# Moving the per-edge row addition of the fast path from the Vector engine into PSUM accumulation on the Tensor engine, with the semaphores that go with it

A Trainium2 kernel in raw Bass, reviewed for correctness before it was run.

## The reference

~~~python
import numpy as np
import jax
import jax.numpy as jnp
def _softmax(x, axis=-1):
    return jax.nn.softmax(x, axis=axis)
def _gelu(x):
    return jax.nn.gelu(x, approximate=True)
def _silu(x):
    return jax.nn.silu(x)
def _sigmoid(x):
    return jax.nn.sigmoid(x)
def _layernorm(x, axis=-1, eps=1e-05):
    m = jnp.mean(x, axis=axis, keepdims=True)
    v = jnp.var(x, axis=axis, keepdims=True)
    return (x - m) / jnp.sqrt(v + eps)
def _scatter_add(tgt, idx, src, axis=0):
    return tgt.at[idx].add(src)
def _segment_sum(src, seg, n):
    return jax.ops.segment_sum(src, seg, n)
kernel_name = 'mk_gnn_preln_d1_gnn_r8_ac0864'
def setup_inputs(seed: int=0):
    np.random.seed(seed)
    _w = jnp.asarray
    def _rec_inputs():
        import jax
        import jax.numpy as jnp
        _gk = jax.random.key(seed)
        x = -0.0005121 + 1.001 * jax.random.normal(jax.random.fold_in(_gk, 1), (12500, 64), jnp.float32)
        src = jax.random.randint(jax.random.fold_in(_gk, 2), (200000,), 0, 12500, jnp.int32)
        dst = jnp.minimum((12500 * jax.random.uniform(jax.random.fold_in(_gk, 3), (200000,)) ** 2.0).astype(jnp.int32), 99999)
        _o = jnp.argsort(dst, stable=True)
        src = src[_o]
        dst = dst[_o]
        return (x, src, dst)
    x, src, dst = _rec_inputs()
    def _L0_gnn_setup():
        import jax, jax.numpy as jnp
        import numpy as np
        N_NODES = 6250
        N_EDGES = 100000
        D_FEAT = 64
        D_HID = 128
        key = jax.random.key(seed)
        k_hid, k_w1, k_w2, k_src, k_dst = jax.random.split(key, 5)
        hid = jax.random.normal(k_hid, (N_NODES, D_FEAT), dtype=jnp.float32)
        W1 = jax.random.normal(k_w1, (2 * D_FEAT, D_HID), dtype=jnp.float32) * (1.0 / np.sqrt(2 * D_FEAT))
        b1 = jnp.zeros((D_HID,), dtype=jnp.float32)
        W2 = jax.random.normal(k_w2, (D_HID, D_FEAT), dtype=jnp.float32) * (1.0 / np.sqrt(D_HID))
        b2 = jnp.zeros((D_FEAT,), dtype=jnp.float32)
        src_idx = jax.random.randint(k_src, (N_EDGES,), 0, N_NODES, dtype=jnp.int64 if jax.config.jax_enable_x64 else jnp.int32)
        dst_idx = jax.random.randint(k_dst, (N_EDGES,), 0, N_NODES, dtype=jnp.int64 if jax.config.jax_enable_x64 else jnp.int32)
        return {'hid': hid, 'W1': W1, 'b1': b1, 'W2': W2, 'b2': b2, 'src_idx': src_idx, 'dst_idx': dst_idx}
    _L0_gnn_all = _L0_gnn_setup()
    _L0_gnn_in = {k: v for k, v in _L0_gnn_all.items() if k in ('W1', 'b1', 'W2', 'b2')}
    del _L0_gnn_all
    return {'x': x, 'src': src, 'dst': dst, 'L0_gnn_W1': _L0_gnn_in['W1'], 'L0_gnn_b1': _L0_gnn_in['b1'], 'L0_gnn_W2': _L0_gnn_in['W2'], 'L0_gnn_b2': _L0_gnn_in['b2']}
def reference(x, src, dst, L0_gnn_W1, L0_gnn_b1, L0_gnn_W2, L0_gnn_b2):
    import jax
    import jax.numpy as jnp
    def _L0_gnn_ref(hid, W1, b1, W2, b2, src_idx, dst_idx):
        import jax, jax.numpy as jnp
        import numpy as np
        N_NODES = 6250
        N_EDGES = 100000
        D_FEAT = 64
        D_HID = 128
        n_nodes = hid.shape[0]
        e = jnp.concatenate([hid[src_idx], hid[dst_idx]], axis=1)
        m = jax.nn.relu(e @ W1 + b1) @ W2 + b2
        s = jax.ops.segment_sum(m, dst_idx, num_segments=n_nodes)
        cnt = jax.ops.segment_sum(jnp.ones((m.shape[0],), dtype=m.dtype), dst_idx, num_segments=n_nodes)
        return s / jnp.maximum(cnt, 1.0)[:, None]
    h = jnp.maximum(_layernorm(x, axis=-1), 0.0)
    x = x + _L0_gnn_ref(h, L0_gnn_W1, L0_gnn_b1, L0_gnn_W2, L0_gnn_b2, src, dst)
    return x
_drawn_inputs = setup_inputs
def setup_inputs(seed=0):
    import zlib
    import numpy as np
    out = dict(_drawn_inputs(seed))
    spreads = {'L0_gnn_b1': (0.0, 0.1), 'L0_gnn_b2': (0.0, 0.1)}
    factors = {}
    for name, (base, spread) in spreads.items():
        noise = np.random.default_rng([zlib.crc32(name.encode()), seed]).standard_normal(out[name].shape)
        drawn = base * np.exp(spread * noise) if base else spread * noise
        out[name] = jnp.asarray(drawn.astype(out[name].dtype))
    for name, factor in factors.items():
        out[name] = (out[name] * factor).astype(out[name].dtype)
    return out
~~~

## The kernel before

This version passed the check below.

Parts that the change does not touch are left out, as marked.

~~~python
from contextlib import ExitStack
import concourse.bass as bass
from concourse import mybir
F32 = mybir.dt.float32
BF16 = mybir.dt.bfloat16
I32 = mybir.dt.int32
ALU = mybir.AluOpType
ACT = mybir.ActivationFunctionType
AX = mybir.AxisListType
NODES, FEAT, HID, EDGES = 12500, 64, 128, 200000
EPS = 1e-5
NP = 125
NT = NODES // NP
PAIRS = NT // 2
SPLIT = 112
UNIT = 4
UNITS = -(-PAIRS // UNIT)
LOADS = (0, 1, 3, 6, 9, UNITS)
STAGES, HS = 4, 2
WIN = 128
QE = 512
QUADS = -(-EDGES // QE)
FULL = EDGES // QE
REST = EDGES - FULL * QE
CHUNKS = -(-EDGES // 128)
QT = -(-QUADS // 128)
RAW, RAW_A = 10, 6
RAW_AFTER = {3: 1, 4: 3, 5: 5, 6: 7, 7: 9, 8: 11, 9: 12}
RING = 36
WINDOWS = 8
MEMBERS = 4
FAR = 255.0
PAD = 65535
MOST = NODES // WIN + 2
ACOLS = 12800
BT = 4
BATCHES = NT // BT
LATE = 4
RISE = NODES / (EDGES / QE) ** 2
# ... lines 40 to 46 left out
MEAN_AT = [min(last_quad(b) + 3, QUADS + 2) for b in range(BATCHES)]
STORES = (0, 4, 8, 12, 16, 20, 23, 24, BATCHES)
def gnn_kernel(nc, x, src, dst, W1, b1, W2, b2, out):
    p_table = nc.dram_tensor("p_table", [NODES, HID], F32).ap()
    q_table = nc.dram_tensor("q_table", [NODES + WIN, HID], F32).ap()
    ctx = ExitStack()
    with ctx:
        def sb(name, shape, dt=F32):
            return ctx.enter_context(nc.sbuf_tensor(name, shape, dt))
        def sem(name):
            return ctx.enter_context(nc.semaphore(name))
        def sems(names):
            return [sem(n) for n in names.split()]
        ident = sb("ident", [128, 128])
# ... lines 61 to 81 left out
        NE = QT * QE
        ZERO_DVE, ZERO_ACT = (2 * NE, 2 * NE + 3800), (2 * NE + 3800, 2 * NE + 6600)
# ... lines 84 to 103 left out
        P_AT, UNIT_COLS = RAW * 512, 2 * UNIT * HID
        HT_AT = RING * 512 - PAIRS * NP
        RAW_AT = HT_AT - 4 * RAW * FEAT
        HT_SLOT, RAW_SLOT = HT_AT // 512, RAW_AT // 512
        p_stage = [slots[0:NP, P_AT + k * UNIT_COLS:P_AT + (k + 1) * UNIT_COLS] for k in range(STAGES)]
        ht = slots[:, HT_AT:HT_AT + PAIRS * NP].rearrange("p (b n) -> p b n", n=NP)
        raw_h = slots[:, RAW_AT:RAW_AT + 4 * RAW * FEAT].rearrange("p (j f) -> p j f", f=FEAT)
        raw_t = sb("raw_t", [128, 2, 2, 128])
        spans_i = raw_t[0:1, :, :, :].rearrange("o n k e -> o (n k e)").bitcast(I32)
        work = sb("work", [128, STAGES * UNIT_COLS])
        q_stage = [work[0:NP, k * UNIT_COLS:(k + 1) * UNIT_COLS] for k in range(STAGES)]
        qw = work[:, 0:1024].rearrange("p (k h) -> p k h", k=WINDOWS)
        member = work[:, 1024:3072].rearrange("p (k c w) -> p k c w", k=MEMBERS, c=4)
        spreads = [work[:, 3072:3584], work[:, 3584:4096], raw_t[:, :, :, :].rearrange("p n k e -> p (n k e)")]
        windows_of = member[0:1, 1, :, :].rearrange("o c w -> o (c w)").bitcast(I32)
        bank = [ctx.enter_context(nc.psum_tensor(f"bank{i}", [128, 512], F32)) for i in range(8)]
        z_bank, u_bank, row_bank = [bank[0], bank[1], bank[5]], bank[2:4], bank[4]
        o = bank[7][0:NP, WIN:WIN + BT * (FEAT + 1)].rearrange("p (t f) -> p t f", t=BT)
        v_bank = bank[6][0:FEAT + 1, 0:WIN]
        columns_p = bank[7][:, 0:WIN]
        h_bank, rows_bank = bank[0:2], (bank[2:4], bank[4:6])
        idents, consts, pads, w1_zero, eps_there, zeroed, ident16_done, ones_done, fold_done = sems(
            "idents consts pads w1_zero eps_there zeroed ident16_done ones_done fold_done")
        w_in, b1_in, w2_in, b2_in, idx_in, src_in, dst_in, q_pad = sems(
            "w_in b1_in w2_in b2_in idx_in src_in dst_in q_pad")
        x_in = [sem(f"x_in{n}") for n in range(len(LOADS) - 1)]
        stats_done, two_done, diff_done, var_done, sq_done, m2_done, std_done, rstd_done, shift_done = sems(
            "stats_done two_done diff_done var_done sq_done m2_done std_done rstd_done shift_done")
        h_done, ht_psum, ht_done, p_psum, q_psum, p_staged, q_staged = sems(
            "h_done ht_psum ht_done p_psum q_psum p_staged q_staged")
        p_out, q_out = ([sem(f"{table}_out{k}") for k in range(STAGES)] for table in "pq")
        raw_in = sems("raw_in_a raw_in_b")
        raw_h_done, raw_psum, raw_turned, raw_p_psum, raw_p_done = sems(
            "raw_h_done raw_psum raw_turned raw_p_psum raw_p_done")
        src_cast, src_psum, src_table, dst_cast, dst_psum, dst_table, row_table = sems(
            "src_cast src_psum src_table dst_cast dst_psum dst_table row_table")
        low_done, high_done, real_done, span_done, limit_done, early_done, worst_done, base_psum, base_done, windows, \
            span_psum, span_done_i, worst_done_i, widest_done = sems(
                "low_done high_done real_done span_done limit_done early_done worst_done base_psum base_done windows "
                "span_psum span_done_i worst_done_i widest_done")
        v_zero, columns_done = sems("v_zero columns_done")
        gathered = [sem(f"gathered{k}") for k in range(RING)]
        window_in = [sem(f"window_in{k}") for k in range(WINDOWS)]
        row_done, spread_done, zq_done, z_done, r_done, u_psum, u_copied, v_psum, v_done = sems(
            "row_done spread_done zq_done z_done r_done u_psum u_copied v_psum v_done")
        o_psum, most_done, inverse_done, mean_done, out_done = sems("o_psum most_done inverse_done mean_done out_done")
        windows_shifted, windows_counted, rows_in, rows_used, w_loaded, m_made, m_turned, m_spread, q_spread, z_made, \
            r_made, u_made, u_moved, v_made, item_done, all_added = sems(
                "windows_shifted windows_counted rows_in rows_used w_loaded m_made m_turned m_spread q_spread z_made "
                "r_made u_made u_moved v_made item_done all_added")
        block = ctx.enter_context(nc.Block())
        x_v = x.rearrange("(b p j) f -> p b (j f)", p=NP, j=2)
        out_v = out.rearrange("(b p j) f -> p b (j f)", p=NP, j=2)
        p_v = p_table.rearrange("(b p j) h -> p b (j h)", p=NP, j=2)
        q_v = q_table[0:NODES, :].rearrange("(b p j) h -> p b (j h)", p=NP, j=2)
        def pairs(tiles):
            return tiles.rearrange("p (b j) f -> p b (j f)", j=2)
        def columns_of(table, t):
            return table[:, 512 * t:512 * (t + 1)].rearrange("e (q c) -> e c q", c=4)
        def tile_of(b):
            return b[:, :].rearrange("e (c q) -> e c q", c=4)
        def edges_of(table, t):
            if t == 0:
                return table[:, t, :].rearrange("q (e c) -> q c e", c=4)
            return table[:, t, :].rearrange("q (c e) -> q c e", c=4)
        def chunks_of(n):
            return CHUNKS - 4 * n if n == QUADS - 1 else 4
        def unit_pairs(u):
            return min(UNIT, PAIRS - UNIT * u)
# ... lines 173 to 176 left out
        def all_out(k):
            return 32 * len(range(k, UNITS, STAGES))
        def slot(n):
            return n % RING
        def rows_landed(n):
            return 64 * (n // RING - (slot(n) < RAW)) + 16 * chunks_of(n)
        def first_nodes(eng, n):
            _, nodes = nc.values_load_multi_w_load_instructions(
# ... lines 185 to 197 left out
        def first_rows_in(eng):
            eng.wait_ge(raw_p_done, RAW)
            for k in range(RAW, RING):
                eng.wait_ge(gathered[k], 64)
        def items(eng, per_quad, per_window, after=None):
            count_items = eng.alloc_register("items")
# ... lines 204 to 216 left out
        def _(sp):
# ... lines 218 to 226 left out
            sp.dma_start(idx_raw[:, :].rearrange("p (n c) -> p n c", c=4),
                         src[0:RAW * QE].rearrange("(n p c) -> p n c", p=128, c=4)).then_inc(idx_in, 16)
            for n, (u, to) in enumerate(zip(LOADS, LOADS[1:])):
                b = slice(UNIT * u, min(UNIT * to, PAIRS))
                tiles = pairs(xs[:, 2 * b.start:2 * b.stop, :])
                sp.dma_start(tiles[0:SPLIT], x_v[0:SPLIT, b, :]).then_inc(x_in[n], 16)
                sp.dma_start(tiles[SPLIT:NP], x_v[SPLIT:NP, b, :]).then_inc(x_in[n], 16)
            sp.wait_ge(pads, 1)
            load_edges(src, src_i, src_in)
            def store_units(table, stage, staged, stored):
                for u in range(UNITS):
                    b = slice(UNIT * u, UNIT * u + unit_pairs(u))
                    rows = stage[u % STAGES].rearrange("p (b h) -> p b h", h=2 * HID)[:, 0:unit_pairs(u), :]
                    sp.wait_ge(staged, banks_to(u + 1))
                    sp.dma_start(table[0:SPLIT, b, :], rows[0:SPLIT]).then_inc(stored[u % STAGES], 16)
                    sp.dma_start(table[SPLIT:NP, b, :], rows[SPLIT:NP]).then_inc(stored[u % STAGES], 16)
            store_units(p_v, p_stage, p_staged, p_out)
            sp.wait_ge(pads, 2)
            load_edges(dst, dst_i, dst_in)
            sp.wait_ge(zeroed, 1)
            sp.dma_start(q_table[NODES:NODES + WIN, :], zeros[0:WIN, :]).then_inc(q_pad, 16)
            store_units(q_v, q_stage, q_staged, q_out)
            for k in range(STAGES):
                sp.wait_ge(q_out[k], all_out(k))
            sp.wait_ge(q_pad, 16)
            sp.wait_ge(windows, 1)
            def store_means(k):
                b, to = STORES[k], STORES[k + 1]
                tiles, s = pairs(xs[:, BT * b:BT * to, :]), slice(BT * b // 2, BT * to // 2)
                sp.wait_ge(mean_done, to)
                sp.dma_start(out_v[0:SPLIT, s, :], tiles[0:SPLIT]).then_inc(out_done, 16)
                sp.dma_start(out_v[SPLIT:NP, s, :], tiles[SPLIT:NP]).then_inc(out_done, 16)
            def fast():
                stores = 0
                for n in range(QUADS):
                    k = n % WINDOWS
                    if n >= WINDOWS:
                        sp.wait_ge(zq_done, n - WINDOWS + 1)
                    if n % 8 == 0:
                        firsts = first_nodes(sp, n)
                    sp.dma_start(qw[:, k, :], q_table[bass.ds(firsts[n % 8], WIN), :]).then_inc(window_in[k], 16)
                    if n == MEAN_AT[STORES[stores + 1] - 1] + WINDOWS + 3:
                        store_means(stores)
                        stores += 1
                while stores < len(STORES) - 1:
                    store_means(stores)
                    stores += 1
            def general():
                def load_general(n, j, m):
                    low_n = sp.value_load(base_i[0:1, bass.ds(n, 1)], min_val=0, max_val=NODES - 1)
                    at = window_start(sp, low_n, j)
                    sp.wait_ge(item_done, m)
                    sp.dma_start(qw[:, 0, :], q_table[bass.ds(at, WIN), :]).then_inc(w_loaded, 16)
                items(sp, None, load_general)
                for k in range(len(STORES) - 1):
                    store_means(k)
            if_one_window(sp, fast, general)
            sp.wait_ge(out_done, 32 * (len(STORES) - 1))
        @block.gpsimd
        def _(pool):
            nc.gpsimd.memset(ident[:, :], 0.0).then_inc(idents, 1)
            pool.wait_ge(idents, 1)
            nc.gpsimd.affine_select(out=ident[:, :], in_=ident[:, :], compare_op=ALU.not_equal, fill=1.0,
                                    base=0, pattern=[[-1, 128]], channel_multiplier=1).then_inc(idents, 1)
            nc.gpsimd.iota(columns[:, :], pattern=[[1, WIN]], base=0, channel_multiplier=0,
                           allow_small_or_imprecise_dtypes=True).then_inc(consts, 1)
            nc.gpsimd.iota(rows_f[:, :], pattern=[[0, 1]], base=0, channel_multiplier=1,
                           allow_small_or_imprecise_dtypes=True).then_inc(consts, 1)
            nc.gpsimd.iota(shift[:, :], pattern=[[WIN, MOST]], base=0, channel_multiplier=0,
                           allow_small_or_imprecise_dtypes=True).then_inc(consts, 1)
            pool.wait_ge(idx_in, 16)
            for n in range(RAW):
                if n in RAW_AFTER:
                    pool.wait_ge(ht_done, RAW_AFTER[n])
# ... lines 301 to 306 left out
            def gather(n):
                if n == RAW or n % 128 == 0:
                    pool.wait_ge(src_table, n // 128 + 1)
                if n == RAW_SLOT:
                    pool.wait_ge(raw_psum, RAW)
                if n == HT_SLOT:
                    pool.wait_ge(q_psum, UNITS)
                if n >= RING:
                    pool.wait_ge(u_psum, n - RING + 1)
                for j in range(chunks_of(n)):
                    nc.gpsimd.indirect_dma_start(
                        out=g[:, slot(n), j * HID:(j + 1) * HID], out_offset=None, in_=p_table,
                        in_offset=bass.IndirectOffsetOnAxis(ap=src_e[:, 4 * n + j:4 * n + j + 1], axis=0))\
                        .then_inc(gathered[slot(n)], 16)
            def fast():
                for n in range(RING, QUADS):
# ... lines 323 to 337 left out
        def _(act):
            nc.scalar.preload_act_table(ACT.Sqrt)
            act.wait_ge(w1_zero, 1)
            for half in (0, 1):
                act.dma_start(w1[FEAT * half:FEAT * (half + 1), half, :, :],
                              W1.rearrange("(a f) h -> f a h", a=2)).then_inc(w_in, 16)
            act.dma_start(b1_all[:, :], b1.rearrange("(o h) -> o h", o=1).to_broadcast([NP, HID])).then_inc(b1_in, 16)
            act.dma_start(w2[:, :], W2).then_inc(w2_in, 16)
            act.wait_ge(fold_done, 1)
# ... lines 347 to 359 left out
            def ht_of(u):
                b = slice(UNIT * u, UNIT * u + unit_pairs(u))
                act.wait_ge(ht_psum, u + 1)
                nc.scalar.activation(ht[:, b, :], h_bank[u % 2][:, 0:NP * unit_pairs(u)]
                                     .rearrange("p (b n) -> p b n", n=NP), ACT.Relu).then_inc(ht_done, 1)
            def p_of(u):
                act.wait_ge(p_psum, u + 1)
# ... lines 367 to 384 left out
            def raw_h_of(n):
                act.wait_ge(shift_done, len(LOADS) + (n >= RAW_A))
                for j in range(4 * n, 4 * n + 4):
                    last = nc.scalar.activation(raw_h[:, j, :], raw_h[:, j, :], ACT.Relu,
                                                bias=r_shift[:, j:j + 1], scale=r_rstd[:, j:j + 1])
                last.then_inc(raw_h_done, 1)
# ... lines 391 to 396 left out
            def raw_p_of(n):
                act.wait_ge(raw_p_psum, n + 1)
                nc.scalar.copy(g[:, n, :], bank[6 + n % 2][:, :]).then_inc(raw_p_done, 1)
            root_of(len(LOADS) - 1, 128, r_var[:, 0:4 * RAW_A])
            raw_h_of(0)
            for n in range(RAW):
                raw_t_of(n)
                if n + 1 == RAW_A:
                    root_of(len(LOADS), 128, r_var[:, 4 * RAW_A:4 * RAW])
                if n + 1 < RAW:
                    raw_h_of(n + 1)
                raw_p_of(n)
            for t in range(1, QT):
                src_of(t, bank[6 + t % 2])
            act.wait_ge(base_psum, 1)
            nc.scalar.copy(base[:, :], bank[0][:, :]).then_inc(base_done, 1)
            no_sums(ZERO_ACT[1], ACOLS)
            act.wait_ge(dst_psum, QT)
            act.wait_ge(row_table, QT)
            no_sums(0, 2 * NE)
            def relu(n):
                w = HID * chunks_of(n)
                act.wait_ge(z_done, n + 1)
                nc.scalar.activation(g[:, slot(n), 0:w], g[:, slot(n), 0:w], ACT.Relu).then_inc(r_done, 1)
            def copy_sums(n):
                act.wait_ge(u_psum, n + 1)
                nc.scalar.copy(sums_u[:, n % 2, :], u_bank[n % 2][:, 0:WIN]).then_inc(u_copied, 1)
            def fast():
                for n in range(QUADS + 1):
                    if n < QUADS:
                        relu(n)
                    if n >= 1:
                        copy_sums(n - 1)
            def general():
                first_rows_in(act)
                def window_general(n, j, m):
                    act.wait_ge(m_turned, m)
                    nc.scalar.copy(spreads[0], row_bank[:, :]).then_inc(m_spread, 1)
                    act.wait_ge(z_made, m)
                    nc.scalar.activation(g[:, 2, :], g[:, 1, :], ACT.Relu).then_inc(r_made, 1)
                    act.wait_ge(u_made, m)
                    nc.scalar.copy(sums_u[:, 0, :], u_bank[0][:, 0:WIN]).then_inc(u_moved, 1)
# ... lines 439 to 441 left out
        def _(dve):
# ... lines 443 to 448 left out
            dve.wait_ge(idents, 2)
            nc.vector.tensor_copy(fold[:, :], ident[0:FEAT + 1, 0:FEAT + 1]).then_inc(fold_done, 1)
            nc.vector.tensor_copy(ident16[:, :], ident[:, :]).then_inc(ident16_done, 1)
            nc.vector.memset(sums[:, ZERO_DVE[0]:ZERO_DVE[1]], 0.0).then_inc(v_zero, 1)
            def squares_of(n, st, a_two, a_diff, a_var):
                dve.wait_ge(stats_done, n + 1)
                nc.vector.tensor_tensor(a_two, st[:, :, 1], st[:, :, 4], ALU.add).then_inc(two_done, 1)
                nc.vector.tensor_tensor(a_diff, st[:, :, 1], st[:, :, 4], ALU.subtract).then_inc(diff_done, 1)
                nc.vector.tensor_tensor(a_var, st[:, :, 2], st[:, :, 5], ALU.add).then_inc(var_done, 1)
                dve.wait_ge(diff_done, n + 1)
                nc.vector.scalar_tensor_tensor(a_diff, a_diff, 16.0, a_diff, ALU.mult, ALU.mult).then_inc(sq_done, 1)
                dve.wait_ge(var_done, n + 1)
                dve.wait_ge(sq_done, n + 1)
                nc.vector.tensor_tensor(a_var, a_var, a_diff, ALU.add).then_inc(m2_done, 1)
            def scales_of(n, a_two, a_std, a_rstd, a_shift):
                dve.wait_ge(std_done, n + 1)
# ... lines 465 to 509 left out
            def q_of(u):
# ... lines 511 to 513 left out
                for m in range(banks_of(u)):
                    nc.vector.tensor_tensor(q_stage[u % STAGES][:, 512 * m:512 * (m + 1)]
                                            .rearrange("p (t h) -> p t h", h=HID),
                                            rows_bank[(UNITS + u) % 2][m][0:NP, :].rearrange("p (t h) -> p t h", h=HID),
                                            b1_all[:, :].unsqueeze(1).to_broadcast([NP, 4, HID]),
                                            ALU.add).then_inc(q_staged, 1)
            raw_scales(len(LOADS) - 1, 0, RAW_A)
            nc.vector.tensor_copy(src_f[:, 1:QT, :], src_i[:, 1:QT, :]).then_inc(src_cast, 1)
# ... lines 522 to 536 left out
            for t in range(QT):
                nc.vector.tensor_scalar(limit[:, t:t + 1], rows_f[:, :], float(128 * t - LATE), 0.0,
                                        ALU.add, ALU.max).then_inc(limit_done, 1)
            dve.wait_ge(limit_done, QT)
            nc.vector.scalar_tensor_tensor(limit[:, :], limit[:, :], RISE, limit[:, :],
# ... lines 542 to 549 left out
            nc.vector.scalar_tensor_tensor(worst[:, :], early[:, :], float(WIN), span[:, :],
                                           ALU.mult, ALU.add).then_inc(worst_done, 1)
            for t in range(QT):
                nc.vector.tensor_scalar(rel_q[:, t, :].rearrange("q (c e) -> q c e", c=4), edges_of(dst_f, t),
                                        low[:, t:t + 1], FAR, ALU.subtract, ALU.min).then_inc(row_table, 1)
            dve.wait_ge(span_psum, 2)
            nc.vector.tensor_copy(worst_i[:, :], bank[2][0:1, :]).then_inc(worst_done_i, 1)
            dve.wait_ge(worst_done_i, 1)
            nc.vector.tensor_reduce(widest[:, :], worst_i[:, 0:QUADS], AX.X, ALU.max).then_inc(widest_done, 1)
            nc.vector.tensor_copy(spans_i[:, :], bank[1][0:1, :]).then_inc(span_done_i, 1)
            dve.wait_ge(base_done, 1)
            nc.vector.tensor_copy(base_i[:, :], base[0:1, :]).then_inc(windows, 1)
            for t in range(QT):
                dve.wait_ge(dst_psum, t + 1)
                w = base[:, 128 * t:128 * (t + 1)].rearrange("e (o q) -> e o q", o=1)
                nc.vector.tensor_tensor(columns_of(rel_e, t), tile_of(bank[t % 2]), w.to_broadcast([128, 4, 128]),
                                        ALU.subtract).then_inc(dst_table, 1)
            dve.wait_ge(src_table, QT)
            nc.vector.tensor_copy(columns_p, columns[:, :]).then_inc(columns_done, 1)
            for k in range(STAGES):
                dve.wait_ge(q_out[k], all_out(k))
            def spread_of(n):
                w = 128 * chunks_of(n)
                dve.wait_ge(row_done, n + 1)
                nc.vector.tensor_scalar(spreads[n % 3][:, 0:w], row_bank[:, 0:w], rows_f[:, :], None,
                                        ALU.is_equal).then_inc(spread_done, 1)
            def members_of(n):
                if n >= MEMBERS:
                    dve.wait_ge(v_psum, n - MEMBERS + 1)
                nc.vector.tensor_tensor(member[:, n % MEMBERS, :, :],
                                        columns_p.unsqueeze(1).to_broadcast([128, 4, WIN]),
                                        rel_e[:, 4 * n:4 * n + 4].unsqueeze(2).to_broadcast([128, 4, WIN]),
                                        ALU.is_equal)
            def add_rows(n):
                w = HID * chunks_of(n)
                rows_n = g[:, slot(n), 0:w]
                dve.wait_ge(zq_done, n + 1)
                if n < RAW:
                    dve.wait_ge(raw_p_done, n + 1)
                else:
                    dve.wait_ge(gathered[slot(n)], rows_landed(n))
                nc.vector.tensor_tensor(rows_n, z_bank[n % 3][:, 0:w], rows_n, ALU.add).then_inc(z_done, 1)
            def add_sums(n, at):
                v = sums[:, bass.ds(at, WIN)]
                dve.wait_ge(v_psum, n + 1)
                nc.vector.tensor_tensor(v, v, v_bank, ALU.add).then_inc(v_done, 1)
            def means(b):
                k = b % 2
                dve.wait_ge(o_psum, b + 1)
                if b >= 2:
                    dve.wait_ge(mean_done, b - 1)
                nc.vector.tensor_scalar(most[:, k, :], o[:, :, FEAT], 1.0, None, ALU.max).then_inc(most_done, 1)
                dve.wait_ge(most_done, b + 1)
                nc.vector.reciprocal(inverse[:, k, :], most[:, k, :]).then_inc(inverse_done, 1)
                dve.wait_ge(inverse_done, b + 1)
                for i in range(BT):
                    t = BT * b + i
                    last = nc.vector.scalar_tensor_tensor(xs[:, t, :], o[:, i, 0:FEAT], inverse[:, k, i:i + 1],
                                                          xs[:, t, :], ALU.mult, ALU.add)
                last.then_inc(mean_done, 1)
            def fast():
                spread_of(0)
                spread_of(1)
                dve.wait_ge(dst_table, QT)
                dve.wait_ge(columns_done, 1)
                dve.wait_ge(windows, 1)
                members_of(0)
                dve.wait_ge(v_zero, 4)
                for n in range(QUADS + 4):
                    if n + 2 < QUADS:
                        spread_of(n + 2)
                    if n < QUADS:
                        add_rows(n)
                    if n + 1 < QUADS:
                        if n - 1 in MEAN_AT:
                            dve.wait_ge(o_psum, MEAN_AT.index(n - 1) + 1)
                        members_of(n + 1)
                    if 2 <= n < QUADS + 2:
                        if (n - 2) % 8 == 0:
                            firsts = first_nodes(dve, n - 2)
                        add_sums(n - 2, firsts[(n - 2) % 8])
                    for b in range(BATCHES):
                        if MEAN_AT[b] + 1 == n:
                            means(b)
            def general():
                first_rows_in(dve)
                dve.wait_ge(dst_table, QT)
                dve.wait_ge(span_done_i, 1)
                nc.vector.tensor_scalar(windows_of[:, :], spans_i[:, :], WIN.bit_length() - 1, None,
                                        ALU.arith_shift_right).then_inc(windows_shifted, 1)
                dve.wait_ge(windows_shifted, 1)
                nc.vector.tensor_scalar(windows_of[:, :], windows_of[:, :], 1, None, ALU.add)\
                    .then_inc(windows_counted, 1)
                dve.wait_ge(v_zero, 4)
                dve.sem_inc(item_done, 1)
                dve.sem_inc(rows_used, 1)
                def window_general(n, j, m):
# ... lines 647 to 651 left out
                    for k in range(4):
                        last = nc.vector.tensor_scalar(member[:, 0, k, :], columns[:, :], shift[:, bass.ds(j, 1)],
                                                       rel_e[:, bass.ds(n * 4 + k, 1)], ALU.add, ALU.is_equal)
                    last.then_inc(m_made, 1)
                    dve.wait_ge(q_spread, m)
                    dve.wait_ge(rows_in, gathers)
                    nc.vector.tensor_tensor(g[:, 1, :], z_bank[0][:, :], g[:, 0, :], ALU.add).then_inc(z_made, 1)
                    dve.wait_ge(v_made, m)
                    nc.vector.tensor_tensor(v, v, v_bank, ALU.add).then_inc(item_done, 1)
                def quad_done(n):
                    dve.sem_inc(rows_used, 1)
# ... lines 663 to 668 left out
        def _(pe):
# ... lines 670 to 718 left out
            def products_raw(n):
# ... lines 720 to 722 left out
                else:
                    pe.wait_ge(raw_p_done, n - 1)
                for k in range(2):
                    last = nc.tensor.matmul(bank[6 + n % 2][:, 256 * k:256 * (k + 1)], raw_t[:, n % 2, k, :],
# ... lines 727 to 735 left out
            pe.wait_ge(src_cast, 2)
            pe.wait_ge(raw_p_done, RAW)
            for t in range(1, QT):
                if t >= 3:
                    pe.wait_ge(src_table, t - 1)
                turn_edges(src_f, t, bank[6 + t % 2], src_psum)
            pe.wait_ge(low_done, 1)
            pe.wait_ge(raw_turned, RAW)
            for t in range(QT):
                last = nc.tensor.matmul(bank[0][:, 128 * t:128 * (t + 1)], low[:, t:t + 1].to_broadcast([128, 128]),
                                        ident[:, :], start=True, stop=True)
            last.then_inc(base_psum, 1)
            pe.wait_ge(span_done, 1)
            pe.wait_ge(worst_done, 1)
            pe.wait_ge(q_staged, banks_to(UNITS))
            for of, to in ((span, bank[1]), (worst, bank[2])):
                for t in range(QT):
                    last = nc.tensor.matmul(to[0:1, 128 * t:128 * (t + 1)], of[:, t:t + 1], ident[:, :],
                                            start=True, stop=True)
                last.then_inc(span_psum, 1)
            pe.wait_ge(dst_cast, 1)
# ... lines 757 to 759 left out
            turn_edges(dst_f, 1, bank[1], dst_psum)
            for t in range(2, QT):
                pe.wait_ge(dst_table, t - 1)
                turn_edges(dst_f, t, bank[t % 2], dst_psum)
            pe.wait_ge(ones_done, 1)
            pe.wait_ge(w2_in, 16)
            pe.wait_ge(b2_in, 16)
            pe.wait_ge(row_table, QT)
            pe.wait_ge(ident16_done, 1)
            pe.wait_ge(dst_table, QT)
            pe.wait_ge(src_table, QT)
            pe.wait_ge(worst_done_i, 1)
            def broadcast_rows(n):
                w = 128 * chunks_of(n)
                if n:
                    pe.wait_ge(spread_done, n)
                nc.tensor.matmul(row_bank[:, 0:w], ident16[:, n % 128:n % 128 + 1].to_broadcast([128, 128]),
                                 rel_q[:, n // 128, 0:w], start=True, stop=True).then_inc(row_done, 1)
            def spread_q(n):
                pe.wait_ge(spread_done, n + 1)
                pe.wait_ge(window_in[n % WINDOWS], 16 * (n // WINDOWS + 1))
                for c in range(chunks_of(n)):
                    last = nc.tensor.matmul(z_bank[n % 3][:, HID * c:HID * (c + 1)],
                                            spreads[n % 3][:, 128 * c:128 * (c + 1)], qw[:, n % WINDOWS, :],
                                            start=True, stop=True)
                last.then_inc(zq_done, 1)
            def sum_edges(n):
                pe.wait_ge(r_done, n + 1)
                for c in range(chunks_of(n)):
                    last = nc.tensor.matmul(u_bank[n % 2][:, 0:WIN], g[:, slot(n), HID * c:HID * (c + 1)],
                                            member[:, n % MEMBERS, c, :], start=c == 0, stop=c == chunks_of(n) - 1)
                last.then_inc(u_psum, 1)
            def sum_counts(k, chunks):
                for c in range(chunks):
                    halves = member[:, k, c, :].bitcast(BF16).rearrange("e (w h) -> e w h", h=2)
                    nc.tensor.matmul(v_bank[FEAT:FEAT + 1, :], ones16[:, :], halves[:, :, 1],
                                     start=c == 0, stop=c == chunks - 1)
            def times_w2(n):
                if n:
                    pe.wait_ge(v_done, n)
                sum_counts(n % MEMBERS, chunks_of(n))
                pe.wait_ge(u_copied, n + 1)
                nc.tensor.matmul(v_bank[0:FEAT, :], w2[:, :], sums_u[:, n % 2, :],
                                 start=True, stop=True).then_inc(v_psum, 1)
            def turn_sums(b):
                if b:
                    pe.wait_ge(mean_done, b)
                for i in range(BT):
                    t = BT * b + i
                    first = 2 * NP * (t // 2) + t % 2
                    last = nc.tensor.matmul(o[:, i, :], sums[:, first:first + 2 * NP - 1:2], fold[:, :],
                                            start=True, stop=True)
                last.then_inc(o_psum, 1)
            def fast():
                broadcast_rows(0)
                broadcast_rows(1)
                spread_q(0)
                for n in range(QUADS + 3):
                    if n + 2 < QUADS:
                        broadcast_rows(n + 2)
                    if n + 1 < QUADS:
                        spread_q(n + 1)
                    if 2 <= n < QUADS + 2:
                        times_w2(n - 2)
                    if 1 <= n <= QUADS:
                        sum_edges(n - 1)
                    for b in range(BATCHES):
                        if MEAN_AT[b] == n:
                            pe.wait_ge(v_done, min(n - 1, QUADS))
                            turn_sums(b)
            def general():
                def window_general(n, j, m):
                    loads = pe.to_reg(m * 16)
                    pe.wait_ge(m_made, m)
                    for c in range(4):
                        last = nc.tensor.transpose(row_bank[:, 128 * c:128 * (c + 1)], member[:, 0, c, :], ident[:, :])
                    last.then_inc(m_turned, 1)
                    pe.wait_ge(m_spread, m)
                    pe.wait_ge(w_loaded, loads)
                    for c in range(4):
                        last = nc.tensor.matmul(z_bank[0][:, HID * c:HID * (c + 1)], spreads[0][:, 128 * c:128 * (c + 1)],
                                                qw[:, 0, :], start=True, stop=True)
                    last.then_inc(q_spread, 1)
                    pe.wait_ge(r_made, m)
                    for c in range(4):
                        last = nc.tensor.matmul(u_bank[0][:, 0:WIN], g[:, 2, HID * c:HID * (c + 1)], member[:, 0, c, :],
                                                start=c == 0, stop=c == 3)
                    last.then_inc(u_made, 1)
                    sum_counts(0, 4)
                    pe.wait_ge(u_moved, m)
                    nc.tensor.matmul(v_bank[0:FEAT, :], w2[:, :], sums_u[:, 0, :],
                                     start=True, stop=True).then_inc(v_made, 1)
                items(pe, None, window_general)
                pe.wait_ge(all_added, 1)
# ... lines 854 to 856 left out
_INS = ["x", "src", "dst", "L0_gnn_W1", "L0_gnn_b1", "L0_gnn_W2", "L0_gnn_b2"]
def kernel(**inputs):
# ... lines 859 to 864 left out
    for name in _INS:
        a = _np.ascontiguousarray(inputs[name])
        arrays[f"in_{name}_dram"] = a
        args.append(nc.dram_tensor(f"in_{name}_dram", a.shape, _mybir.dt.from_np(a.dtype), kind="ExternalInput").ap())
    out = nc.dram_tensor("out_0_dram", [NODES, FEAT], F32, kind="ExternalOutput").ap()
# ... lines 870 to 873 left out
~~~

## The change

The fast path should stop spending Vector engine time on adding gathered source rows to the spread destination rows. The Tensor engine adds them itself: each chunk's spread product opens an accumulation group in `z_bank`, and an identity product over the gathered rows closes it. The Scalar engine then applies ReLU directly from PSUM into the row slot. `z_done` moves to the Tensor engine, a new `member_done` publishes the membership masks, and explicit waits replace the ordering that the Vector add used to give.

~~~diff
--- before.py
+++ after.py
@@ -143,10 +143,10 @@
                 "span_psum span_done_i worst_done_i widest_done")
         v_zero, columns_done = sems("v_zero columns_done")
         gathered = [sem(f"gathered{k}") for k in range(RING)]
         window_in = [sem(f"window_in{k}") for k in range(WINDOWS)]
-        row_done, spread_done, zq_done, z_done, r_done, u_psum, u_copied, v_psum, v_done = sems(
-            "row_done spread_done zq_done z_done r_done u_psum u_copied v_psum v_done")
+        row_done, spread_done, member_done, z_done, r_done, u_psum, u_copied, v_psum, v_done = sems(
+            "row_done spread_done member_done z_done r_done u_psum u_copied v_psum v_done")
         o_psum, most_done, inverse_done, mean_done, out_done = sems("o_psum most_done inverse_done mean_done out_done")
         windows_shifted, windows_counted, rows_in, rows_used, w_loaded, m_made, m_turned, m_spread, q_spread, z_made, \
             r_made, u_made, u_moved, v_made, item_done, all_added = sems(
                 "windows_shifted windows_counted rows_in rows_used w_loaded m_made m_turned m_spread q_spread z_made "
@@ -260,9 +260,9 @@
                 stores = 0
                 for n in range(QUADS):
                     k = n % WINDOWS
                     if n >= WINDOWS:
-                        sp.wait_ge(zq_done, n - WINDOWS + 1)
+                        sp.wait_ge(z_done, n - WINDOWS + 1)
                     if n % 8 == 0:
                         firsts = first_nodes(sp, n)
                     sp.dma_start(qw[:, k, :], q_table[bass.ds(firsts[n % 8], WIN), :]).then_inc(window_in[k], 16)
                     if n == MEAN_AT[STORES[stores + 1] - 1] + WINDOWS + 3:
@@ -416,9 +416,9 @@
             no_sums(0, 2 * NE)
             def relu(n):
                 w = HID * chunks_of(n)
                 act.wait_ge(z_done, n + 1)
-                nc.scalar.activation(g[:, slot(n), 0:w], g[:, slot(n), 0:w], ACT.Relu).then_inc(r_done, 1)
+                nc.scalar.activation(g[:, slot(n), 0:w], z_bank[n % 3][:, 0:w], ACT.Relu).then_inc(r_done, 1)
             def copy_sums(n):
                 act.wait_ge(u_psum, n + 1)
                 nc.scalar.copy(sums_u[:, n % 2, :], u_bank[n % 2][:, 0:WIN]).then_inc(u_copied, 1)
             def fast():
@@ -569,8 +569,10 @@
             for k in range(STAGES):
                 dve.wait_ge(q_out[k], all_out(k))
             def spread_of(n):
                 w = 128 * chunks_of(n)
+                if n >= 3:
+                    dve.wait_ge(z_done, n - 2)
                 dve.wait_ge(row_done, n + 1)
                 nc.vector.tensor_scalar(spreads[n % 3][:, 0:w], row_bank[:, 0:w], rows_f[:, :], None,
                                         ALU.is_equal).then_inc(spread_done, 1)
             def members_of(n):
@@ -578,18 +580,9 @@
                     dve.wait_ge(v_psum, n - MEMBERS + 1)
                 nc.vector.tensor_tensor(member[:, n % MEMBERS, :, :],
                                         columns_p.unsqueeze(1).to_broadcast([128, 4, WIN]),
                                         rel_e[:, 4 * n:4 * n + 4].unsqueeze(2).to_broadcast([128, 4, WIN]),
-                                        ALU.is_equal)
-            def add_rows(n):
-                w = HID * chunks_of(n)
-                rows_n = g[:, slot(n), 0:w]
-                dve.wait_ge(zq_done, n + 1)
-                if n < RAW:
-                    dve.wait_ge(raw_p_done, n + 1)
-                else:
-                    dve.wait_ge(gathered[slot(n)], rows_landed(n))
-                nc.vector.tensor_tensor(rows_n, z_bank[n % 3][:, 0:w], rows_n, ALU.add).then_inc(z_done, 1)
+                                        ALU.is_equal).then_inc(member_done, 1)
             def add_sums(n, at):
                 v = sums[:, bass.ds(at, WIN)]
                 dve.wait_ge(v_psum, n + 1)
                 nc.vector.tensor_tensor(v, v, v_bank, ALU.add).then_inc(v_done, 1)
@@ -617,10 +610,8 @@
                 dve.wait_ge(v_zero, 4)
                 for n in range(QUADS + 4):
                     if n + 2 < QUADS:
                         spread_of(n + 2)
-                    if n < QUADS:
-                        add_rows(n)
                     if n + 1 < QUADS:
                         if n - 1 in MEAN_AT:
                             dve.wait_ge(o_psum, MEAN_AT.index(n - 1) + 1)
                         members_of(n + 1)
@@ -774,17 +765,27 @@
                 if n:
                     pe.wait_ge(spread_done, n)
                 nc.tensor.matmul(row_bank[:, 0:w], ident16[:, n % 128:n % 128 + 1].to_broadcast([128, 128]),
                                  rel_q[:, n // 128, 0:w], start=True, stop=True).then_inc(row_done, 1)
-            def spread_q(n):
+            def add_rows(n):
+                if n >= 3:
+                    pe.wait_ge(r_done, n - 2)
                 pe.wait_ge(spread_done, n + 1)
                 pe.wait_ge(window_in[n % WINDOWS], 16 * (n // WINDOWS + 1))
                 for c in range(chunks_of(n)):
-                    last = nc.tensor.matmul(z_bank[n % 3][:, HID * c:HID * (c + 1)],
-                                            spreads[n % 3][:, 128 * c:128 * (c + 1)], qw[:, n % WINDOWS, :],
-                                            start=True, stop=True)
-                last.then_inc(zq_done, 1)
+                    nc.tensor.matmul(z_bank[n % 3][:, HID * c:HID * (c + 1)],
+                                     spreads[n % 3][:, 128 * c:128 * (c + 1)], qw[:, n % WINDOWS, :],
+                                     start=True, stop=False)
+                    if c == 0:
+                        if n < RAW:
+                            pe.wait_ge(raw_p_done, n + 1)
+                        else:
+                            pe.wait_ge(gathered[slot(n)], rows_landed(n))
+                    last = nc.tensor.matmul(z_bank[n % 3][:, HID * c:HID * (c + 1)], ident[:, :],
+                                            g[:, slot(n), HID * c:HID * (c + 1)], start=False, stop=True)
+                last.then_inc(z_done, 1)
             def sum_edges(n):
+                pe.wait_ge(member_done, n + 1)
                 pe.wait_ge(r_done, n + 1)
                 for c in range(chunks_of(n)):
                     last = nc.tensor.matmul(u_bank[n % 2][:, 0:WIN], g[:, slot(n), HID * c:HID * (c + 1)],
                                             member[:, n % MEMBERS, c, :], start=c == 0, stop=c == chunks_of(n) - 1)
@@ -812,14 +813,14 @@
                 last.then_inc(o_psum, 1)
             def fast():
                 broadcast_rows(0)
                 broadcast_rows(1)
-                spread_q(0)
+                add_rows(0)
                 for n in range(QUADS + 3):
                     if n + 2 < QUADS:
                         broadcast_rows(n + 2)
                     if n + 1 < QUADS:
-                        spread_q(n + 1)
+                        add_rows(n + 1)
                     if 2 <= n < QUADS + 2:
                         times_w2(n - 2)
                     if 1 <= n <= QUADS:
                         sum_edges(n - 1)
~~~

## The check

The check is the build for the chip, then a run in the instruction-level simulator with its race detector on. The run must end, and the outputs must be finite and agree with the reference within bounds. The ways it can end:

A. it passes
B. a data race: two accesses to the same memory (SBUF, PSUM or DRAM) that nothing orders, a PSUM bank conflict among them
C. a semaphore race: a wait that different increments can meet, or an increment or clear that is not ordered with a wait and can change what the wait sees
D. deadlock or hang: instructions wait on each other for ever, whether the build finds the cycle, the simulator stops, or the run times out
E. NaN or inf turns up in an output or on the way
F. wrong values: finite, but they differ from the reference by more than the check allows
G. a read of memory that was never written or still holds another tile's data, or an access out of bounds
H. the build refuses the kernel: no space, an operand or instruction that the hardware rules do not allow, or a check of the builder such as low-precision accumulation
I. the chip stops the program with an error

## The review, before the run

The change removes an instruction that carried much implicit ordering, so each edge it gave has to be found again.

**z_bank (banks 0, 1, 5).** The Tensor engine writes `z_bank[n % 3]` and `relu(n)` reads it after `z_done >= n + 1`. Reuse is guarded by `pe.wait_ge(r_done, n - 2)`, the increment of `relu(n - 3)`, which read the same bank. For n < 3, the setup users of the banks are closed by the existing waits on `dst_table` and `q_staged`. `u_bank`, `row_bank`, `v_bank` and `bank[7]` are other banks, so the new Scalar read shares no bank with a running product.

**Accumulation.** By the Trainium skill's PSUM page, a starting matmul clears the written bits of the whole bank over its quadrants but keeps the data. Each chunk runs `start=True, stop=False` and then its `start=False, stop=True` partner before the next chunk starts. Clearing bits for chunk 1 therefore only touches a chunk 0 that is already summed. Interleaving all four starts first would have broken this; the code does not.

**Operands.** `ident.T @ g` gives g in [edge, hid] layout, the same as `spreads.T @ qw`. All are fp32, 128 by 128. `ident` is still needed intact by the general path's transposes. All 128 partitions of g are written in each used chunk, and the last quad uses three chunks of g on every engine that touches it.

**g slots.** The identity product waits for `raw_p_done` or `gathered[slot(n)]`. `relu(n)` overwrites the slot only after `z_done`, which sits on the last identity product. `sum_edges` waits on `r_done`, and the next gather waits on `u_psum`. For n = 390 the slot is 30 and the target is 640 + 48 = 688, matching ten full gathers and three chunks. Increments by the next gather into a slot follow the Tensor engine's own wait.

**spreads.** The Vector add used to hold back reuse. Now `dve.wait_ge(z_done, n - 2)` means `add_rows(n - 3)` has finished. `row_bank` is still guarded by `spread_done`.

**member.** Visibility used to come through the add and the ReLU. It now comes from `member_done >= n + 1`, incremented once per quad, 391 in all. `sum_counts(n)` runs later on the same engine. Overwrite waits for `v_psum >= n - 3`, so both readers of quad n - 4 are done.

**qw.** The load of window n waits for `z_done >= n - 7`, so quad n - 8 is finished. `window_in` counts are unchanged.

**bank[7].** `members_of` reads `columns_p` there while `turn_sums` writes o. With M = `MEAN_AT[b]`, `turn_sums` waits for `v_done >= M - 1` (for the last batch, where `min` caps it, 391). That increment comes from `add_sums(M - 2)`, after `members_of(M + 1)` in Vector trip M. `members_of(M + 2)` waits for `o_psum`. Neither edge used the removed add.

**Deadlock.** This deserves the least trust, because the Tensor engine now blocks on `r_done`, `member_done` and gathers.
- In its trip n, `add_rows(n + 1)` needs `relu(n - 2)`. That follows `copy_sums(n - 4)` on the Scalar queue, whose sum was issued in Tensor trip n - 3.
- `sum_edges(n - 1)` needs `members_of(n - 1)`, made in Vector trip n - 2, which needs `v_psum >= n - 4` from Tensor trip n - 3.
- `broadcast_rows(n + 2)` needs `spread_of(n + 1)`, which needs `z_done >= n - 1` from Tensor trip n - 3.
- `gather(n + 1)` needs `u_psum >= n - 34`.

Every edge points to an earlier trip. The first trips hold too, since `spread_of(0)` to `spread_of(2)` need no `z_done`, and the prologue `add_rows(0)` needs only setup, spread 0 and window 0.

**Names and general path.** Every `zq_done` visible in the code is replaced, the semaphore count is unchanged, and the general path's window loop uses its own semaphores.

**Numerics.** One more fp32 product by identity is harmless beside the fp32 products already used.

A 90%, B 3%, C 1%, D 2%, E 0.5%, F 1.5%, G 0.5%, H 1%, I 0.5%.

Forecast: A

## The result

The version passed the check. It also gave the right result on a Trainium2 chip.

## Why

The change deletes the Vector engine's add, so every order that add gave as a side effect has to come from elsewhere. The version passed, and each lost order has a visible replacement. No run with one of them removed is shown, so the slips named below are read from the code and were not run.

**Accumulation in `z_bank`.** Four chunks share one bank and the same partitions. Each spread product uses `start=True, stop=False`, and its identity product follows with `start=False, stop=True` before the next chunk starts. The Trainium skill's page "PSUM — Partial Sum Buffer" states that a starting matmul clears the written bits of the whole bank over the quadrants it writes, while the data stays. A later start therefore meets only finished sums. Four starts issued before the four identity products would have left only chunk 3 accumulating. The other three would hold g alone.

**Reuse of `z_bank`.** Earlier, `spread_of(n)` stood after `add_rows(n - 3)` on the Vector queue, so `spread_done` also implied that the bank had been read. The reader is now the Scalar engine's ReLU, and `pe.wait_ge(r_done, n - 2)` asks for `relu(n - 3)`. `sum_edges(n - 3)`, issued one Tensor trip before `add_rows(n)`, already waits for the same `r_done` target, so in the printed call order this wait is a second guard.

**Reuse of `spreads`.** The deleted add's wait on `zq_done` also kept the Vector engine from overwriting a spread that the Tensor engine still needed. `dve.wait_ge(z_done, n - 2)` in `spread_of` states this order directly, because `add_rows(n - 3)` must then have finished.

**Membership masks.** `members_of` had no increment of its own. `members_of(n)` preceded `add_rows(n)` on the Vector queue, and `z_done` and then `r_done` carried the order to the Tensor engine. With `z_done` raised by the Tensor engine, that chain no longer passes through the Vector engine. `.then_inc(member_done, 1)` and `pe.wait_ge(member_done, n + 1)` replace it. There are 391 increments, one per quad.

**Gathered rows and windows.** The Tensor engine now waits on `raw_p_done` or `gathered[slot(n)]` before the identity product. For n = 390 the slot is 30 and the target is 64 × 10 + 48 = 688. The ReLU overwrites the slot only after `z_done`, which sits on the last identity product. SP reloads a window after `z_done >= n - 7`, so quad n - 8 is done.

**Progress.** In its trip n the Tensor engine first issues `broadcast_rows(n + 2)`, which needs `spread_of(n + 1)` and so `z_done >= n - 1` from Tensor trip n - 3. `add_rows(n + 1)` then needs `relu(n - 2)`. That stands behind `copy_sums(n - 4)` on the Scalar queue, and its sum is from Tensor trip n - 3.

`times_w2(n - 2)` needs `copy_sums(n - 2)`, fed by `sum_edges(n - 2)` in trip n - 1. It also needs `add_sums(n - 3)`, fed by `times_w2(n - 3)` in trip n - 1. The wait before `turn_sums` needs `add_sums(n - 2)`, or the last one where `min` caps the target. Before the last trips, that rests on `broadcast_rows(n + 2)` and `times_w2(n - 2)` of the same Tensor trip, both issued earlier in it. No cycle remains.

**Numbers.** An identity product carries a NaN in one row of g to every row of that chunk's column. This adds no new demand, since `sum_edges` already multiplied every row by a mask.

The evidence does not settle whether each of the other new waits is strictly needed, whether the change is faster, or how the lines left out order the setup.

## On a chip

A simulator pass alone leaves open whether PSUM's written bits on silicon follow the simulator's model. Here the result states that the version also gave the right result on a Trainium2 chip, so this did not spoil that result. Speed and behaviour over repeated runs rest on nothing shown.

## The review in hindsight

The forecast was right. What decided it was finding each order that the removed add had given and matching it to a new line: `r_done` for the banks, `z_done` for the spreads, `member_done` for the masks, and `raw_p_done` or `gathered[slot(n)]` for the gathered rows. The accumulation step, "the next chunk starts" only after the partner product, closed the likeliest source of wrong values.

One step claimed more than it showed. The deadlock paragraph ends with "Every edge points to an earlier trip", but its list omits the waits in `times_w2` on `v_done` and `u_copied`, and the wait on `v_done` before `turn_sums`.

The last of these does not point to an earlier Tensor trip. It needs `add_sums(n - 2)`, which rests on `times_w2(n - 2)` and `broadcast_rows(n + 2)` of the same trip. It is safe only because both are issued before `turn_sums`. The conclusion stands, but the order of calls within the trip had to be part of the argument.

## What to carry to other kernels

When an instruction moves to another engine, list every order that it gave by its place in the old queue, not only its own operands, and find a wait for each. Here that meant a PSUM bank, a spread buffer and a mask whose write in the fast path had no semaphore of its own. When an add becomes accumulation in PSUM and several groups that each open with `start=True` share a bank and quadrants, finish each group before the next `start=True`, since the Trainium skill's PSUM page says that a start clears the written bits of the whole bank there. For progress, check waits that point into the same trip against the order of calls in that trip.
